# A change to a kernel

A Trainium2 kernel in raw Bass. Each change is traced through the code before it is run; then its result is given, and at the end why.

## The inputs

The reference program's inputs, by name, type and shape:

~~~text
L0_attn_x: float32 [32, 256, 128]
L0_attn_Wq: float32 [128, 128]
L0_attn_bq: float32 [128]
L0_attn_Wk: float32 [128, 128]
L0_attn_bk: float32 [128]
L0_attn_Wv: float32 [128, 128]
L0_attn_bv: float32 [128]
L0_attn_Wo: float32 [128, 128]
L0_attn_bo: float32 [128]
L0_attn_prior_lambda: float32 []
L0_ffn_gate_w: float32 [12, 128]
L0_ffn_expert_bias: float32 [12]
L0_ffn_w1: float32 [8, 256, 128]
L0_ffn_w2: float32 [8, 128, 256]
~~~

## The kernel

This version passes the check below. Parts that the changes do not touch are left out, as marked.

~~~python
from contextlib import ExitStack
import concourse.bass as bass
from concourse import mybir
F32 = mybir.dt.float32
F32R = mybir.dt.float32r
BF16 = mybir.dt.bfloat16
I32 = mybir.dt.int32
ALU = mybir.AluOpType
ACT = mybir.ActivationFunctionType
AX = mybir.AxisListType
P = 128
def wait(eng, sem, value):
    if not (isinstance(value, int) and value <= 0):
        eng.wait_ge(sem, value)
def alone(eng, waits_met):
    eng.sem_inc(waits_met, 1)
def bc(ap, axis, n):
    ap = ap.unsqueeze(axis)
    shape = list(ap.shape)
    shape[axis] = n
    return ap.broadcast_to(shape)
def build(nc, x, wq, bq, wk, bk, wv, bv, wo, bo, lam, gate, ebias, w1, w2, ident, tri, prior, out, reach):
    N, D = x.shape
    E = gate.shape[1]
    FE = w1.shape[1] // 256
    L = prior.shape[0]
    H, HD = 16, 8
    TILES = N // P
    NBATCH = N // L
    G, J = 4, 4
    KT = L // P
    QSCALE = float(HD) ** -0.5
    EPS = 1e-5
    LOWEST = -3.0e38
    SEG = ((0, 8), (8, 8), (16, 16), (32, 16), (48, 16), (0, 16), (16, 16), (32, 16), (48, 8), (56, 8))
    NSEG = len(SEG)
    HALF = 5
    TS = max(n for _, n in SEG)
    GS = 256
    groups = [(2 * n * P + FE * (GS - 1)) // GS for _, n in SEG]
    NG = max(groups)
    SLOTS = NG * GS
    FAR = float(8 * SLOTS)
    MAGIC = float(2 ** 23)
    WE = 1024
    RX, RY = 6, 4
    reach += reach % 2
    WIDE = 32 + 2 * reach
    assert reach <= L // 2 - 32
    def through(counts):
        total = [0]
        for c in counts:
            total.append(total[-1] + c)
        return total
    G0 = through(groups)
    T0 = through(n for _, n in SEG)
    K0 = through(n // 4 for _, n in SEG)
    PHASES = {2: (2, 3), 9: (3, 4), 14: (4, 5), 19: (5, 6), 25: (6, 7), 29: (7, 8)}
    ADDS = {-1: (0, 4, 8), 0: (1, 0, 4), 1: (1, 4, 8), NBATCH - 2: (7, 0, 4), NBATCH - 1: (7, 4, 8), NBATCH: (7, 8, 16)}
    for first, q in ((3, 2), (10, 3), (15, 4), (20, 5), (26, 6)):
        for i in range(4):
            ADDS[first + i] = (q, 4 * i, 4 * i + 4)
    def landed(q):
        return sum(32 * SEG[i][1] for i in range(q % 2, q + 1, 2))
    assert D == P and FE * 256 == w1.shape[1] and KT == 2 and G * J == H and E == 12 and FE == 8
    sizes = sorted(set(groups))
    xg_all = {(n, i): nc.dram_tensor(f"xg{n}_{i}", (n * GS, 2 * D), BF16).ap() for n in sizes for i in range(2)}
    yg_all = {(n, i): nc.dram_tensor(f"yg{n}_{i}", (n * GS + 16, D), F32).ap() for n in sizes for i in range(2)}
    kq_kept = nc.dram_tensor("kq_kept", (P, 4, L), BF16).ap()
    xg = [xg_all[n, q % 2] for q, n in enumerate(groups)]
    yg = [yg_all[n, q % 2] for q, n in enumerate(groups)]
    with ExitStack() as ctx:
        def sb(name, shape, dt=F32):
            return ctx.enter_context(nc.sbuf_tensor(name, shape, dt))
        def sem(name):
            return ctx.enter_context(nc.semaphore(name))
        x_all = sb("x_all", [P, TILES * D])
        big = sb("big", [P, 2 * TS * D])
        w1_f = big[:, 0:FE * 256].rearrange("p (e f) -> p e f", f=256)
        w2_f = big[:, FE * 256:].rearrange("p (e f) -> p e f", f=2 * D)
        y_back = big[:].rearrange("p (t c d) -> p t c d", c=2, d=D)
        probs = sb("probs", [P, 2, J, 2 * L])
        w_all = sb("w_all", [P, FE * WE], BF16)
        gate_t = sb("gate_t", [P, E])
        ebias_b = sb("ebias_b", [P, E])
        ident_f = sb("ident_f", [P, P])
        ident_h = sb("ident_h", [P, P], BF16)
        tri_f = sb("tri_f", [P, P])
        tri_h = sb("tri_h", [P, P], BF16)
# ... lines 90 to 113 left out
        tanh_gap = sb("tanh_gap", [P, TS])
        wts = sb("wts", [P, 4, 2, TS])
        z0 = sb("z0", [P, TS])
        z1 = sb("z1", [P, TS])
# ... lines 118 to 177 left out
        o_n = sb("o_n", [P, KT, D])
        o_hi = sb("o_hi", [P, L], BF16)
        o_lo = sb("o_lo", [P, L], BF16)
        o_b = sb("o_b", [P, KT, D])
        banks = ctx.enter_context(nc.psum_tensor("banks", [P, 8, 512], F32))
        x_in = [sem(f"x_in{s}") for s in range(HALF)]
        consts_in, w1_in, w2_in, gate_in, attn_in = (
            sem("consts_in"), sem("w1_in"), sem("w2_in"), sem("gate_in"), sem("attn_in"))
        zero_in = {k: sem(f"zero_in{k[0]}_{k[1]}") for k in xg_all}
        out_stored = sem("out_stored")
        pool_set, dve_set, pool_split, ffn_ready, tri_ready, attn_ready, attn_pool_ready = (
            sem("pool_set"), sem("dve_set"), sem("pool_split"), sem("ffn_ready"), sem("tri_ready"), sem("attn_ready"),
            sem("attn_pool_ready"))
        waits_met = sem("waits_met")
        R = {n: sem(f"r_{n}") for n in (
            "stats_done aggr_done eps_added rstd_done xn_ready xn_turned xtf_ready gate_done hi_done split_done "
            "step gap_ready tanh_ready weights_ready chosen_ready ranked_done ranks_read "
            "owners_ready slots_ready zero_added").split()}
        C = {n: sem(f"c_{n}") for n in (
            "up_done hi_ready lo_ready down_done y_ready").split()}
        scattered = [sem(f"scattered{i}") for i in range(2)]
        cols_in = [sem(f"cols_in{i}") for i in range(RX)]
        y_out = [sem(f"y_out{i}") for i in range(RY)]
        gathered = [sem(f"gathered{t}") for t in range(TS)]
        kq_in = [sem(f"kq_in{i}") for i in range(2)]
        kq_out = sem("kq_out")
        combined = sem("combined")
        A = {n: sem(f"a_{n}") for n in (
            "stats_done var_ready rstd_ready rstd_step norm_step xn_ready xn_turned xt_hi_ready xt_ready "
            "kq_done kq_hi_ready kq_ready v_done v_ready "
            "raw_done max_done max_step cols_ready cols_turned shift_ready "
            "st_done exp_done pv_done ot_ready ot_turned rden_step o_ready "
            "on_turned o_hi_ready o_ready2 proj_done biased x_added").split()}
        def tile_cols(t, n=1):
            return x_all[:, bass.ds(t * D, n * D)]
        block = ctx.enter_context(nc.Block())
        @block.sync
        def _(sp):
            x_tiles = x.rearrange("(n p) d -> p n d", p=P)
            xv = x_all[:].rearrange("p (n d) -> p n d", d=D)
            def load_x(q):
                t0, nt = SEG[q]
                sp.dma_start(xv[:, t0:t0 + nt, :], x_tiles[:, t0:t0 + nt, :]).then_inc(x_in[q], 16)
            load_x(0)
            sp.dma_start(ident_f[:], ident).then_inc(consts_in, 16)
            sp.dma_start(tri_f[:], tri).then_inc(consts_in, 16)
            sp.dma_start(gate_t[:], gate).then_inc(gate_in, 16)
            sp.dma_start(ebias_b[:], ebias.broadcast_to([P, E])).then_inc(gate_in, 16)
            def clear(n, i):
                sp.dma_start(xg_all[n, i].rearrange("(n p) c -> p n c", p=P),
                             bc(zeros[:], 1, 2 * n)).then_inc(zero_in[n, i], 16)
                sp.dma_start(yg_all[n, i][n * GS:n * GS + 16, :], zeros[0:16, :].bitcast(F32)).then_inc(zero_in[n, i], 16)
            load_x(1)
            sp.wait_ge(pool_set, 1)
            clear(sizes[0], 0)
# ... lines 233 to 247 left out
            def load_cols(q, g):
                n = G0[q] + g
                if g == 0:
                    sp.wait_ge(scattered[q % 2], landed(q))
                wait(sp, C["up_done"], n + 1 - RX)
                sp.dma_start_transpose(x_cols[:, n % RX], xg[q][g * GS:(g + 1) * GS, :]).then_inc(cols_in[n % RX], 16)
            def store_y(q, g):
                n = G0[q] + g
                if g == 0 and q >= 2:
                    sp.wait_ge(combined, T0[q - 1])
                wait(sp, C["y_ready"], n + 1)
                rows = yg[q][g * GS:(g + 1) * GS, :]
                sp.dma_start(rows.rearrange("(j p) d -> p j d", p=P), y_rows[:, n % RY]).then_inc(y_out[n % RY], 16)
            def store_out(q):
                t0, nt = SEG[q]
                sp.wait_ge(combined, T0[q + 1])
                sp.dma_start(out_tiles[:, t0:t0 + nt, :], xv[:, t0:t0 + nt, :]).then_inc(out_stored, 16)
            out_tiles = out.rearrange("(n p) d -> p n d", p=P)
            AHEAD = RX + 3
            def experts(q, begun=0):
                for g in range(groups[q] + AHEAD):
                    if begun <= g < groups[q]:
                        load_cols(q, g)
                    if g >= AHEAD:
                        store_y(q, g - AHEAD)
            def keep_rows(b):
                sp.wait_ge(A["kq_hi_ready"], b + 1)
                sp.wait_ge(A["kq_ready"], b + 1)
                wait(sp, kq_in[(b - 1) % 2], 96 * ((b - 1) // 2 + 1))
                for part, rows in enumerate((kq_hi, kq_lo)):
                    sp.dma_start(kq_kept[:, 2 * part:2 * part + 2, :], rows[:]).then_inc(kq_out, 16)
            def operand_rows(b):
                sp.wait_ge(kq_out, 32 * (b + 1))
                wait(sp, A["st_done"], 16 * (b - 1))
                for dst, which, parts in ((k_op, 1, (0, 0, 1)), (q_in, 0, (0, 1, 0))):
                    for r in range(3):
                        sp.dma_start(
                            dst[r::4, b % 2, :, :],
                            kq_kept[:, 2 * parts[r] + which, :].rearrange("(g i) c -> i g c", g=G)).then_inc(kq_in[b % 2], 16)
# ... lines 287 to 293 left out
            operand_rows(0)
            for b in range(-1, NBATCH - 2):
                if b in PHASES:
                    experts(PHASES[b][0], RX)
# ... lines 298 to 309 left out
            store_out(9)
            sp.wait_ge(out_stored, 16 * (NSEG - HALF))
        U, Y, GR, TF = (0, 1), (2, 3), 4, 7
        ST, MX, PV, M = (0, 1), (2, 3), (4, 5), (6, 7)
        RK = 256
        @block.tensor
        def _(pe):
            def turn_tokens(q, k):
                m = K0[q] + k
                wait(pe, R["xn_ready"], m + 1)
                wait(pe, R["xtf_ready"], m)
                for t in range(4):
                    mm = pe.transpose(banks[:, TF, bass.ts(t, P)], xn[:, 4 * k + t, :], ident_f[:])
                mm.then_inc(R["xn_turned"], 1)
            def gate_logits(q, k):
                m = K0[q] + k
                wait(pe, R["xtf_ready"], m + 1)
                if k == 0:
                    wait(pe, R["ranks_read"], q)
                for t in range(4):
                    mm = pe.matmul(banks[:, GR, bass.ts(4 * k + t, E)], xt_f[:, k % 2, bass.ts(t, P)], gate_t[:],
                                   start=True, stop=True)
                mm.then_inc(R["gate_done"], 1)
            def count_ranks(q):
                nt = SEG[q][1]
                wait(pe, R["chosen_ready"], q + 1)
                if q == 0:
                    pe.wait_ge(tri_ready, 1)
                pe.matmul(banks[:, GR, RK:RK + nt * E], tri_h[:], chosen[:, 0:nt * E], start=True, stop=False,
                          skip_group_check=True)
                for k in range(1, nt + 1):
                    mm = pe.matmul(banks[:, GR, RK + k * E:RK + (nt + 1) * E], ones_h[:],
                                   chosen[:, 0:(nt + 1 - k) * E], start=False, stop=k == nt, skip_group_check=True)
                mm.then_inc(R["ranked_done"], 1)
            def route(q):
                nk = SEG[q][1] // 4
                for k in range(nk):
                    turn_tokens(q, k)
                    if k >= 1:
                        gate_logits(q, k - 1)
                gate_logits(q, nk - 1)
                count_ranks(q)
            def load_owners(q, g):
                n = min(8, groups[q] - g)
                return nc.values_load_multi_w_load_instructions(
                    owner[0:1, q % 4, g:g + n], engines=[pe.engine], min_val=0, max_val=(FE - 1) * WE,
                    skip_runtime_bounds_check_because="owner is min(FE - 1) times WE")[1]
# ... lines 357 to 384 left out
            def experts(q, nxt=None):
                held = {}
                ng = groups[q]
                nk = SEG[nxt][1] // 4 if nxt else 0
                pe.wait_ge(R["owners_ready"], q + 1)
                for g in range(max(ng + 2, 18 if nk else 0)):
# ... lines 391 to 404 left out
            def banks_left(b):
                pe.wait_ge(A["exp_done"], 16 * b)
                pe.wait_ge(A["max_done"], 16 * b + 10 if b < NBATCH else 16 * b)
                pe.wait_ge(A["ot_ready"], 2 * b - 1)
                wait(pe, A["shift_ready"], 2 * b + 1 if b < NBATCH else 2 * b)
                wait(pe, A["biased"], b - 1)
            def banks_back(q, nxt=None):
                pe.wait_ge(C["hi_ready"], G0[q + 1])
                pe.wait_ge(C["y_ready"], G0[q + 1])
                if nxt:
                    pe.wait_ge(R["xtf_ready"], K0[nxt + 1])
                    pe.wait_ge(R["ranks_read"], nxt + 1)
            pe.wait_ge(consts_in, 32)
# ... lines 418 to 426 left out
            def turn_tokens_of(b):
                wait(pe, A["xn_ready"], b + 1)
                wait(pe, A["kq_ready"], b)
                wait(pe, A["biased"], b - 3)
                for t in range(KT):
                    mm = pe.transpose(banks[:, M[0], bass.ts(t, P)], a_xn[:, t, :], ident_f[:])
                mm.then_inc(A["xn_turned"], 1)
            def project(b):
                wait(pe, A["xt_ready"], b + 1)
                for which, w_hi, w_lo in ((0, wq_hi, wq_lo), (1, wk_hi, wk_lo)):
                    o = banks[:, M[0], bass.ts(which, L)]
                    pe.matmul(o, w_hi[:], a_xt_hi[:], start=True, stop=False)
                    pe.matmul(o, w_hi[:], a_xt_lo[:], start=False, stop=False)
                    mm = pe.matmul(o, w_lo[:], a_xt_hi[:], start=False, stop=True)
                mm.then_inc(A["kq_done"], 1)
            def raw_half(par, v, k):
                gp, qt, j = v // 8, v % 8 // 4, v % 4
                r, g = 32 * j, 2 * gp + k
                return pe.matmul(banks[:, MX[v % 2], bass.ts(k, L)],
                                 q_in[r:r + 32, par, g, bass.ts(qt, P)], k_op[r:r + 32, par, g, :],
                                 start=True, stop=True)
            def score_half(par, u, k):
                gp, kt, j = u // 8, u % 8 // 4, u % 4
                r, g = 32 * j, 2 * gp + k
                return pe.matmul(banks[:, ST[u % 2], bass.ts(k, L)], k_op[r:r + 32, par, g, bass.ts(kt, P)],
                                 q_op[r:r + 32, g, :], start=k == 0, stop=True, skip_group_check=True)
# ... lines 453 to 469 left out
            def add_band(bank, tile, r):
                i = 4 * tile + r
                c0, c1 = max(0, 32 * i - reach), min(L, 32 * i + 32 + reach)
                first = c0 - 32 * i + reach
                return pe.matmul(banks[32 * r:32 * r + 32, bank, :].rearrange("p (k c) -> p k c", k=2)[:, :, c0:c1],
                                 thirds[:], bc(band_parts[:, first:first + c1 - c0], 1, 2),
                                 start=False, stop=True, skip_group_check=True)
            def prior_to_scores(b, u0):
                for u in (u0, u0 + 1):
                    for r in range(4):
                        mm = add_band(ST[u % 2], u % 8 // 4, r)
                    mm.then_inc(A["st_done"], 1)
# ... lines 482 to 495 left out
            def turn_cols(b, par, gp):
                wait(pe, A["cols_ready"], 2 * b + gp + 1)
                o = banks[:, M[1], :].bitcast(BF16)
                for k in range(2):
                    for qt in range(KT):
                        mm = pe.transpose(o[:, bass.ts(2 * k + qt, P)],
                                          max_cols[:, gp, k, qt].rearrange("p j c -> p (j c)"), ident_h[:])
                mm.then_inc(A["cols_turned"], 1)
            def turn(b, par, ahead=True, main=True, behind=True):
                nxt = 1 - par
                for s in range(8):
# ... lines 507 to 531 left out
                    if s == 3:
                        if main:
                            weighted(b, par, 1)
                            wait(pe, A["v_ready"], min(b + 2, NBATCH))
                            turn_cols(b, par, 1)
                        if b + 2 < NBATCH:
                            project(b + 2)
                    if s == 4:
                        if main:
                            weighted(b, par, 2)
                        if behind:
                            wait(pe, A["ot_ready"], 2 * b)
                            wait(pe, A["o_ready2"], b - 1)
                            wait(pe, A["shift_ready"], 2 * b + 2 if main else 2 * b)
                            for qt in range(KT):
                                if qt == 1:
                                    wait(pe, A["kq_ready"], min(b + 3, NBATCH))
                                    wait(pe, A["biased"], b - 1)
                                for g in range(G):
# ... lines 551 to 553 left out
                    if s == 5:
                        if main:
                            weighted(b, par, 3)
                        if behind:
# ... lines 558 to 561 left out
                    if s == 6:
                        if main:
                            weighted(b, par, 4)
                        if behind:
# ... lines 566 to 572 left out
                    if s == 7:
                        if ahead:
# ... lines 575 to 577 left out
                            turn_cols(b + 1, nxt, 0)
                        if main:
                            weighted(b, par, 5)
            turn_tokens_of(0)
            project(0)
            turn(-1, 1, main=False, behind=False)
            turn(0, 0, behind=False)
            for b in range(1, NBATCH - 1):
                if b in PHASES:
                    q, nxt = PHASES[b]
# ... lines 588 to 590 left out
                turn(b, b % 2)
            turn(NBATCH - 1, 1, ahead=False)
            turn(NBATCH, 0, ahead=False, main=False)
            route(9)
            experts(8)
            experts(9)
        @block.scalar
        def _(act):
            def token_cols(q, k):
                m = K0[q] + k
                wait(act, R["xn_turned"], m + 1)
                wait(act, R["gate_done"], m - 1)
                act.activation(xt_f[:, k % 2, :], banks[:, TF, :], ACT.Copy).then_inc(R["xtf_ready"], 1)
            def weigh(q):
                wait(act, R["gap_ready"], q + 1)
                wait(act, R["weights_ready"], q)
                nt = SEG[q][1]
                act.activation(tanh_gap[:, 0:nt], gap[:, 0:nt], ACT.Tanh, scale=0.5).then_inc(R["tanh_ready"], 1)
            def route(q):
                for k in range(SEG[q][1] // 4):
                    token_cols(q, k)
                weigh(q)
            def silu(q, g):
                n = G0[q] + g
                wait(act, C["up_done"], n + 1)
                wait(act, C["lo_ready"], n - 2)
                act.activation(h_f[:, n % 3, :], banks[:, U[n % 2], :], ACT.Silu)
                wait(act, C["down_done"], n - 3)
                act.activation(h_hi[:, n % 4, :], banks[:, U[n % 2], :], ACT.Silu).then_inc(C["hi_ready"], 1)
            def take_y(q, g):
                n = G0[q] + g
                wait(act, C["down_done"], n + 1)
                wait(act, y_out[n % RY], 16 * (n // RY))
                act.activation(y_rows[:, n % RY].rearrange("p j d -> p (j d)"), banks[:, Y[n % 2], 0:GS],
                               ACT.Copy).then_inc(C["y_ready"], 1)
            def experts(q, nxt=None):
                ng = groups[q]
                nk = SEG[nxt][1] // 4 if nxt else 0
                for g in range(max(ng + 2, 17 if nk else 0)):
                    if g < ng:
                        silu(q, g)
                    if 2 <= g < ng + 2:
                        take_y(q, g - 2)
                    if 8 <= g < 8 + nk:
                        token_cols(nxt, g - 8)
                    if nk and g == 16:
                        weigh(nxt)
# ... lines 638 to 642 left out
            def token_cols_of(b):
                wait(act, A["xn_turned"], b + 1)
                wait(act, A["v_done"], b)
                act.activation(a_xt_hi[:], banks[:, M[0], 0:L], ACT.Copy).then_inc(A["xt_hi_ready"], 1)
            def high_part(b):
                wait(act, A["kq_done"], b + 1)
                wait(act, kq_out, 32 * b)
                for which in range(2):
                    i = act.activation(kq_hi[:, which, :], banks[:, M[0], bass.ts(which, L)], ACT.Identity,
                                       bias=bias_col[:, which:which + 1])
                i.then_inc(A["kq_hi_ready"], 1)
            def turn(b, par, ahead=True, main=True, behind=True):
                for s in range(8):
                    for u in (2 * s, 2 * s + 1):
                        if main:
                            q = u // 4
                            wait(act, A["st_done"], 16 * b + u + 1)
                            wait(act, A["pv_done"], 8 * b + 2 * q - 2)
                            act.activation(probs[:, q % 2, u % 4, :], banks[:, ST[u % 2], :],
                                           ACT.Exp).then_inc(A["exp_done"], 1)
                    if s == 2 and behind:
                        wait(act, A["pv_done"], 8 * b)
                        wait(act, A["ot_turned"], 2 * b - 2)
                        act.activation(ot_sb[:, 2:4, :].rearrange("p g c -> p (g c)"),
                                       banks[:, PV[1], :], ACT.Copy).then_inc(A["ot_ready"], 1)
                    if s == 2 and b + 2 < NBATCH:
                        token_cols_of(b + 2)
                    if s == 3 and b + 2 < NBATCH:
                        high_part(b + 2)
                    if s == 5 and behind:
                        wait(act, A["on_turned"], b)
                        wait(act, A["proj_done"], b - 1)
                        act.activation(o_hi[:], banks[:, M[1], 0:L], ACT.Copy).then_inc(A["o_hi_ready"], 1)
                    if s == 6 and main:
                        wait(act, A["pv_done"], 8 * b + 4)
                        wait(act, A["ot_turned"], 2 * b)
                        act.activation(ot_sb[:, 0:2, :].rearrange("p g c -> p (g c)"),
                                       banks[:, PV[0], :], ACT.Copy).then_inc(A["ot_ready"], 1)
            token_cols_of(0)
            high_part(0)
            turn(-1, 1, main=False, behind=False)
            turn(0, 0, behind=False)
            for b in range(1, NBATCH - 1):
                if b in PHASES:
                    experts(*PHASES[b])
                turn(b, b % 2)
            turn(NBATCH - 1, 1, ahead=False)
            turn(NBATCH, 0, ahead=False, main=False)
            route(9)
            experts(8)
            experts(9)
        @block.gpsimd
        def _(pool):
# ... lines 696 to 701 left out
            pool.iota(first_slot[:], pattern=[[GS, NG]], base=0, channel_multiplier=0,
                      allow_small_or_imprecise_dtypes=True)
            pool.iota(rank[:], pattern=[[-1, E]], base=E, channel_multiplier=0,
                      allow_small_or_imprecise_dtypes=True).then_inc(pool_set, 1)
            pool.memset(neg_half[:], -0.5)
            pool.memset(q_in[:], 0.0).then_inc(pool_set, 1)
            def token_root(q):
                pool.wait_ge(R["aggr_done"], q + 1)
                nt = SEG[q][1]
                pool.tensor_scalar(var_eps[:, 0:nt], meanvar[:, 0:nt, 1], EPS, 1.0, ALU.add,
                                   ALU.mult).then_inc(R["eps_added"], 1)
                pool.wait_ge(R["eps_added"], q + 1)
                pool.tensor_tensor(rstd[:, 0:nt], var_eps[:, 0:nt], neg_half[:, 0:nt],
                                   ALU.pow).then_inc(R["rstd_done"], 1)
            def scatter_rows(q, t0, t1):
                if t0 == 0:
                    pool.wait_ge(R["split_done"], K0[q + 1])
                    pool.wait_ge(R["slots_ready"], q + 1)
                    pool.wait_ge(zero_in[groups[q], q % 2], 32)
                    if q >= 2:
                        pool.wait_ge(C["up_done"], G0[q - 1])
                for t in range(t0, t1):
                    for c in range(2):
                        pool.indirect_dma_start(
                            xg[q], bass.IndirectOffsetOnAxis(slots[:, q % 4, c, t:t + 1], 0),
                            xs[:, q % 2, t, :], None, bounds_check=groups[q] * GS - 1,
                            oob_is_err=False).then_inc(scattered[q % 2], 16)
            def gather_rows(q, t0, t1):
                if t0 == 0:
                    for r in range(RY):
                        pool.wait_ge(y_out[r], 16 * ((G0[q + 1] - r + RY - 1) // RY))
                wait(pool, combined, T0[q] + t1 - TS)
                for t in range(t0, t1):
                    for c in range(2):
                        i = (T0[q] + t) % TS
                        pool.indirect_dma_start(
                            y_back[:, i, c, :], None, yg[q],
                            bass.IndirectOffsetOnAxis(slots[:, q % 4, c, t:t + 1], 0)).then_inc(gathered[i], 16)
            def attention_constants():
                n = [0]
                def done(ins):
                    n[0] += 1
                    ins.then_inc(pool_split, 1)
                    pool.wait_ge(pool_split, n[0])
                def split(hi, lo, src):
                    done(pool.tensor_copy(hi, src))
                    return pool.tensor_tensor(lo, src, hi, ALU.subtract)
                pool.memset(max_cols[:], 0.0)
                done(pool.memset(v_op[:], 0.0))
                pool.memset(v_op[:, :, :, :, HD:HD + 1], 1.0)
                pool.wait_ge(attn_in, 208)
                pool.wait_ge(dve_set, 3)
                split(wq_hi[:], wq_lo[:], wq_s[:])
                split(wk_hi[:], wk_lo[:], wstage[:, 1, :])
                split(wv_hi[:], wv_lo[:], wstage[:, 2, :])
                split(wo_hi[:], wo_lo[:], wstage[:, 3, :]).then_inc(attn_pool_ready, 1)
            def root(S, b, n, ve, rs, mv):
                wait(pool, S["var_ready"], b + 1)
                alone(pool, waits_met)
                pool.tensor_scalar(ve[:], mv[:, :, 1], EPS, 1.0, ALU.add, ALU.mult).then_inc(S["rstd_step"], 1)
                wait(pool, S["rstd_step"], b + 1)
                wait(pool, S["xn_ready"], b)
                pool.tensor_tensor(rs[:], ve[:], neg_half[:, 0:n], ALU.pow).then_inc(S["rstd_ready"], 1)
            def norm_apply(S, b, tile0, n, mv, rs, dst):
                wait(pool, S["var_ready"], b + 1)
                wait(pool, S["xn_turned"], b)
                pool.tensor_tensor(dst[:], tile_cols(tile0, n).rearrange("p (t d) -> p t d", d=D),
                                   bc(mv[:, :, 0], 2, D), ALU.subtract).then_inc(S["norm_step"], 1)
                wait(pool, S["norm_step"], b + 1)
                wait(pool, S["rstd_ready"], b + 1)
                pool.tensor_tensor(dst[:], dst[:], bc(rs[:], 2, D), ALU.mult).then_inc(S["xn_ready"], 1)
            def batch_norm(b):
                root(A, b, KT, a_var_eps, a_rstd, a_meanvar)
                norm_apply(A, b, KT * b, KT, a_meanvar, a_rstd, a_xn)
            def scatter_turns(q, b, nb=4):
                for i in range(SEG[q][1] // nb):
                    scatter_rows(q, nb * i, nb * i + nb)
                    if i % 2 == 0:
                        batch_norm(b + 3 + i // 2)
            def gather_turns(q, b, nb=4):
                for i in range(SEG[q][1] // nb):
                    gather_rows(q, nb * i, nb * i + nb)
                    if i % 2 == 0:
                        batch_norm(b + 3 + i // 2)
            def norm_turns(b0, b1):
                for b in range(b0, b1):
                    batch_norm(b + 3)
# ... lines 789 to 806 left out
            gather_turns(3, 9)
            scatter_turns(4, 11)
            norm_turns(13, 14)
            token_root(5)
            gather_turns(4, 14)
            scatter_turns(5, 16)
            norm_turns(18, 19)
            token_root(6)
            gather_turns(5, 19)
            scatter_turns(6, 21)
            norm_turns(23, 25)
            token_root(7)
            gather_turns(6, 25)
            scatter_turns(7, 27)
            token_root(8)
            gather_rows(7, 0, 16)
            scatter_rows(8, 0, 8)
            token_root(9)
            scatter_rows(9, 0, 8)
            gather_rows(8, 0, 8)
            gather_rows(9, 0, 8)
        @block.vector
        def _(dve):
            def norm_stats(S, b, tile0, n, st, mv):
                q = next(i for i in range(HALF) if SEG[i][0] + SEG[i][1] > tile0)
                dve.wait_ge(combined, T0[q] + tile0 + n - SEG[q][0])
                wait(dve, S["stats_done"], b)
                for t in range(n):
                    i = dve.bn_stats(st[:, t, :], tile_cols(tile0 + t))
                i.then_inc(S["stats_done"], 1)
                wait(dve, S["stats_done"], b + 1)
                wait(dve, S["xn_ready"], b)
                alone(dve, waits_met)
                for t in range(n):
                    i = dve.bn_aggr(mv[:, t, :], st[:, t, :])
                i.then_inc(S["var_ready"], 1)
            steps = [0]
            def link(ins):
                steps[0] += 1
                ins.then_inc(R["step"], 1)
                dve.wait_ge(R["step"], steps[0])
            def token_stats(q, k):
                t0 = SEG[q][0]
                if k == 0 and q < HALF:
                    dve.wait_ge(x_in[q], 16)
                if k == 0 and q >= HALF:
                    dve.wait_ge(A["x_added"], (t0 + SEG[q][1]) // KT)
                for t in range(4 * k, 4 * k + 4):
                    i = dve.bn_stats(stats[:, t, :], tile_cols(t0 + t))
                i.then_inc(R["stats_done"], 1)
            def token_moments(q):
                dve.wait_ge(R["stats_done"], K0[q + 1])
                wait(dve, R["xn_ready"], K0[q])
                for t in range(SEG[q][1]):
                    i = dve.bn_aggr(meanvar[:, t, :], stats[:, t, :])
                i.then_inc(R["aggr_done"], 1)
            def token_norm(q, k):
                m = K0[q] + k
                dve.wait_ge(R["rstd_done"], q + 1)
                wait(dve, R["xn_turned"], K0[q])
                for t in range(4 * k, 4 * k + 4):
                    i = dve.tensor_scalar(xn[:, t, :], tile_cols(SEG[q][0] + t), meanvar[:, t, 0:1],
                                          rstd[:, t:t + 1], ALU.subtract, ALU.mult)
                i.then_inc(R["xn_ready"], 1)
                if q >= 2:
# ... lines 872 to 878 left out
            def first_choice(q):
                nt = SEG[q][1]
                dve.wait_ge(R["gate_done"], K0[q + 1])
                link(dve.tensor_tensor(logits[:, 0:nt], banks[:, GR, 0:nt * E].rearrange("p (t e) -> p t e", e=E),
                                       bc(ebias_b[:], 1, nt), ALU.add))
                link(dve.tensor_reduce(top0[:, 0:nt], logits[:, 0:nt], AX.X, ALU.max))
                link(dve.tensor_tensor(eq[:, 0:nt], logits[:, 0:nt], bc(top0[:, 0:nt], 2, E), ALU.is_equal))
                link(dve.tensor_tensor(ranked[:, 0:nt], eq[:, 0:nt], bc(rank[:], 1, nt), ALU.mult))
                link(dve.tensor_reduce(first0[:, 0:nt], ranked[:, 0:nt], AX.X, ALU.max))
                link(dve.tensor_tensor(hot0[:, 0:nt], bc(rank[:], 1, nt), bc(first0[:, 0:nt], 2, E), ALU.is_equal))
            def second_choice(q):
                nt = SEG[q][1]
                link(dve.scalar_tensor_tensor(masked[:, 0:nt], hot0[:, 0:nt], LOWEST, logits[:, 0:nt], ALU.mult, ALU.add))
                link(dve.tensor_reduce(top1[:, 0:nt], masked[:, 0:nt], AX.X, ALU.max))
                wait(dve, R["tanh_ready"], q)
                dve.tensor_tensor(gap[:, 0:nt], top0[:, 0:nt], top1[:, 0:nt], ALU.subtract).then_inc(R["gap_ready"], 1)
                link(dve.tensor_tensor(eq[:, 0:nt], masked[:, 0:nt], bc(top1[:, 0:nt], 2, E), ALU.is_equal))
                link(dve.tensor_tensor(ranked[:, 0:nt], eq[:, 0:nt], bc(rank[:], 1, nt), ALU.mult))
                link(dve.tensor_reduce(first1[:, 0:nt], ranked[:, 0:nt], AX.X, ALU.max))
                link(dve.tensor_tensor(hot1[:, 0:nt], bc(rank[:], 1, nt), bc(first1[:, 0:nt], 2, E), ALU.is_equal))
                wait(dve, R["ranked_done"], q)
                dve.tensor_tensor(chosen[:, 0:nt * E].rearrange("p (t e) -> p t e", e=E), hot0[:, 0:nt], hot1[:, 0:nt],
                                  ALU.add).then_inc(R["chosen_ready"], 1)
            def weights(q):
                nt = SEG[q][1]
                dve.wait_ge(R["tanh_ready"], q + 1)
                dve.tensor_scalar(wts[:, q % 4, 0, 0:nt], tanh_gap[:, 0:nt], 0.25, 0.25, ALU.mult, ALU.add)
                dve.tensor_scalar(wts[:, q % 4, 1, 0:nt], tanh_gap[:, 0:nt], -0.25, 0.25, ALU.mult,
                                  ALU.add).then_inc(R["weights_ready"], 1)
                dve.wait_ge(R["weights_ready"], q + 1)
                dve.scalar_tensor_tensor(z0[:, 0:nt], first0[:, 0:nt], float(E - FE), wts[:, q % 4, 0, 0:nt], ALU.is_le, ALU.mult)
                link(dve.scalar_tensor_tensor(z1[:, 0:nt], first1[:, 0:nt], float(E - FE), wts[:, q % 4, 1, 0:nt],
                                              ALU.is_le, ALU.mult))
                link(dve.tensor_tensor(w_zero[:, 0:nt], z0[:, 0:nt], z1[:, 0:nt], ALU.add))
            def expert_bases(q):
                nt = SEG[q][1]
                dve.wait_ge(R["ranked_done"], q + 1)
                counts = banks[:, GR, RK + nt * E:RK + nt * E + FE]
                link(dve.tensor_scalar(n_shift[:], counts, 1.0 / GS, (GS - 1.0) / GS - 0.5 + 0.5 / GS,
                                       ALU.mult, ALU.add))
                link(dve.tensor_scalar(n_round[:], n_shift[:], MAGIC, None, ALU.add))
                link(dve.tensor_scalar(scan0[:, 4:], n_round[:], -MAGIC, float(GS), ALU.add, ALU.mult))
                link(dve.tensor_tensor(scan1[:, 4:], scan0[:, 4:], scan0[:, 3:3 + FE], ALU.add))
                link(dve.tensor_tensor(scan2[:, 4:], scan1[:, 4:], scan1[:, 2:2 + FE], ALU.add))
                link(dve.tensor_tensor(ends[:], scan2[:, 4:], scan2[:, 0:FE], ALU.add))
                dve.tensor_tensor(past[:], bc(first_slot[0:1, :], 2, FE), bc(ends[0:1, :], 1, NG), ALU.is_ge)
                link(dve.tensor_tensor(base[:, 0:FE], ends[:], scan0[:, 4:], ALU.subtract))
            def token_slots(q):
                link(dve.tensor_reduce(owner_f[:], past[:], AX.X, ALU.add))
                dve.tensor_scalar(owner[:, q % 4, 0:NG], owner_f[:], FE - 1.0, float(WE), ALU.min,
                                  ALU.mult).then_inc(R["owners_ready"], 1)
                nt = SEG[q][1]
                dve.tensor_tensor(slot_e[:, 0:nt], banks[:, GR, RK:RK + nt * E].rearrange("p (t e) -> p t e", e=E),
                                  bc(base[:], 1, nt), ALU.add).then_inc(R["ranks_read"], 1)
                dve.wait_ge(R["ranks_read"], q + 1)
                dve.tensor_tensor(pick0[:, 0:nt], slot_e[:, 0:nt], hot0[:, 0:nt], ALU.mult)
                link(dve.tensor_tensor(pick1[:, 0:nt], slot_e[:, 0:nt], hot1[:, 0:nt], ALU.mult))
                dve.tensor_reduce(slot0[:, 0:nt], pick0[:, 0:nt], AX.X, ALU.add)
                link(dve.tensor_reduce(slot1[:, 0:nt], pick1[:, 0:nt], AX.X, ALU.add))
                dve.tensor_scalar(slots[:, q % 4, 0, 0:nt], slot0[:, 0:nt], float(groups[q] * GS), None, ALU.min)
                dve.tensor_scalar(slots[:, q % 4, 1, 0:nt], slot1[:, 0:nt], float(groups[q] * GS), None,
                                  ALU.min).then_inc(R["slots_ready"], 1)
            def add_zero_experts(q, k):
                for t in range(4 * k, 4 * k + 4):
                    xt = tile_cols(SEG[q][0] + t)
                    i = dve.scalar_tensor_tensor(xt, xn[:, t, :], w_zero[:, t:t + 1], xt, ALU.mult, ALU.add)
                i.then_inc(R["zero_added"], 1)
            def route(q):
                nk = SEG[q][1] // 4
# ... lines 948 to 957 left out
                for k in range(nk):
                    add_zero_experts(q, k)
            def combine(q, t):
                n = T0[q] + t
                dve.wait_ge(gathered[n % TS], 32 * (n // TS + 1))
                dve.wait_ge(R["zero_added"], K0[q + 1])
                xt = tile_cols(SEG[q][0] + t)
                link(dve.scalar_tensor_tensor(xt, y_back[:, n % TS, 0, :], wts[:, q % 4, 0, t:t + 1], xt,
                                              ALU.mult, ALU.add))
                dve.scalar_tensor_tensor(xt, y_back[:, n % TS, 1, :], wts[:, q % 4, 1, t:t + 1], xt,
                                         ALU.mult, ALU.add).then_inc(combined, 1)
            def low_part(q, g):
                n = G0[q] + g
                dve.wait_ge(C["hi_ready"], n + 1)
                wait(dve, C["down_done"], n - 3)
                dve.tensor_tensor(h_lo[:, n % 4, :], h_f[:, n % 3, :], h_hi[:, n % 4, :],
                                  ALU.subtract).then_inc(C["lo_ready"], 1)
            def experts(q, nxt=None):
                ng = groups[q]
                nk = SEG[nxt][1] // 4 if nxt else 0
                for g in range(max(ng, 19 + nk if nk else 0)):
                    if g < ng:
                        low_part(q, g)
# ... lines 981 to 999 left out
            def done(ins):
                n[0] += 1
                ins.then_inc(dve_set, 1)
                dve.wait_ge(dve_set, n[0])
            wv4 = w_all[:].rearrange("p (e c) -> p e c", c=WE)
            def first_weights():
                dve.wait_ge(w1_in, 16)
                done(dve.tensor_copy(wv4[:, :, 0:256], w1_f))
                dve.tensor_tensor(wv4[:, :, 256:512], w1_f, wv4[:, :, 0:256],
                                  ALU.subtract).then_inc(ffn_ready, 1)
            def second_weights():
                dve.wait_ge(w2_in, 16)
                done(dve.tensor_copy(wv4[:, :, 512:768], w2_f))
                dve.tensor_tensor(wv4[:, :, 768:1024], w2_f, wv4[:, :, 512:768],
                                  ALU.subtract).then_inc(ffn_ready, 1)
                dve.wait_ge(attn_in, 208)
                dve.tensor_scalar(wq_s[:], wstage[:, 0, :], QSCALE, None, ALU.mult).then_inc(dve_set, 1)
                n[0] += 1
            def attention_constants():
                dve.tensor_scalar(bias_col[:, 0:1], bias_col[:, 0:1], QSCALE, None, ALU.mult)
                iv = ident_f[:].rearrange("p (j c) -> p j c", c=32)
                done(dve.tensor_reduce(k_rows[:, 0:1], iv[:, :, 3:8:4], AX.XY, ALU.add))
                dve.tensor_copy(k_op[:].rearrange("p b g c -> p (b g c)"),
                                k_rows[:, 0:1].broadcast_to([P, 2 * G * L]))
                dve.tensor_scalar(prior_f[:], prior_f[:], lam_b[:, 0:1], None, ALU.mult)
                done(dve.tensor_reduce(thirds_f[:], ident_f[0:96, :].rearrange("p (j c) -> p c j", c=32), AX.X, ALU.add))
                dve.tensor_copy(thirds[:], thirds_f[:])
                done(dve.tensor_scalar(band[:], band[:], lam_b[0:96, 0:1], None, ALU.mult))
                done(dve.tensor_copy(band_parts[:], band[:]))
                done(dve.tensor_tensor(band[:], band[:], band_parts[:], ALU.subtract))
                dve.tensor_copy(band_parts[32:64, :], band[32:64, :])
                done(dve.tensor_copy(band_parts[64:96, :], band[64:96, :]))
                dve.tensor_tensor(band_parts[64:96, :], band[64:96, :], band_parts[64:96, :],
                                  ALU.subtract).then_inc(attn_ready, 1)
# ... lines 1034 to 1045 left out
            MX, M = (2, 3), (6, 7)
            def batch_stats(b):
                norm_stats(A, b, KT * b, KT, a_stats, a_meanvar)
            def maxima(b, v):
                gp, qt, j = v // 8, v % 8 // 4, v % 4
                wait(dve, A["raw_done"], 16 * b + v + 1)
                wait(dve, A["max_done"], 16 * b + v - 1)
                if v % 8 == 0:
                    wait(dve, A["cols_ready"], 2 * b + gp - 1)
                alone(dve, waits_met)
                for k in range(2):
                    i = dve.tensor_tensor_reduce(dump[:, 2 * (v % 2) + k, :], banks[:, MX[v % 2], bass.ts(k, L)],
                                                 prior_f[:, qt, :], 1.0, LOWEST, ALU.add, ALU.max,
                                                 row_max[:, gp, k, qt, j:j + 1])
                i.then_inc(A["max_done"], 1)
            def columns(b, gp):
                wait(dve, A["max_done"], 16 * b + 8 * gp + 8)
                wait(dve, A["cols_turned"], 2 * b + gp - 1)
                rm = row_max[:, gp].rearrange("p k t j -> p (k t) j")
                mc = max_cols[:, gp].rearrange("p k t j c -> p (k t) j c")
                hi, lo = mc[:, :, :, 3], mc[:, :, :, 7]
                dve.tensor_scalar(hi, rm, -1.0, None, ALU.mult).then_inc(A["max_step"], 1)
                wait(dve, A["max_step"], 2 * b + gp + 1)
                dve.scalar_tensor_tensor(lo, rm, -1.0, hi, ALU.mult, ALU.subtract).then_inc(A["cols_ready"], 1)
            def merge(b, par, gp):
                wait(dve, A["cols_turned"], 2 * b + gp + 1)
                dve.wait_ge(kq_in[par], 96 * (b // 2 + 1))
                wait(dve, A["st_done"], 16 * b - 8 + 8 * gp)
                two = slice(2 * gp, 2 * gp + 2)
                dve.tensor_tensor(q_op[:, two, :].rearrange("p g c -> p (g c)"),
                                  banks[:, M[1], :].bitcast(BF16)[:, 0:2 * L],
                                  q_in[:, par, two, :].rearrange("p g c -> p (g c)"), ALU.add).then_inc(A["shift_ready"], 1)
            def token_low(b):
                wait(dve, A["xt_hi_ready"], b + 1)
                dve.tensor_tensor(a_xt_lo[:], banks[:, M[0], 0:L], a_xt_hi[:], ALU.subtract).then_inc(A["xt_ready"], 1)
            def low_part_of(b):
                wait(dve, A["kq_hi_ready"], b + 1)
                for which in range(2):
                    i = dve.scalar_tensor_tensor(kq_lo[:, which, :], banks[:, M[0], bass.ts(which, L)],
                                                 bias_col[:, which:which + 1], kq_hi[:, which, :], ALU.add, ALU.subtract)
                i.then_inc(A["kq_ready"], 1)
            def turn(b, par, ahead=True, main=True, behind=True):
                nxt = 1 - par
                q, t0, t1 = ADDS.get(b, (0, 0, 0))
                for s in range(8):
                    rb, v = (b, 2 * s + 10) if s < 3 else (b + 1, 2 * s - 6)
                    raws = main if s < 3 else ahead
                    if s == 6 and behind:
                        wait(dve, A["o_hi_ready"], b)
                        wait(dve, A["proj_done"], b - 1)
                        dve.tensor_tensor(o_lo[:], banks[:, M[1], 0:L], o_hi[:],
                                          ALU.subtract).then_inc(A["o_ready2"], 1)
                    if raws:
                        maxima(rb, v)
                    if s == 3 and main:
                        merge(b, par, 1)
                    if s == 7 and ahead:
                        merge(b + 1, nxt, 0)
                    if raws:
                        maxima(rb, v + 1)
                    if s == 2 and main:
                        columns(b, 1)
                    if s == 2 and b + 2 < NBATCH:
                        token_low(b + 2)
                    if s == 3 and b + 2 < NBATCH:
                        low_part_of(b + 2)
                    if s == 1 and ahead:
                        wait(dve, A["v_done"], b + 2)
                        for t in range(KT):
                            i = dve.tensor_tensor(v_op[:, nxt, t, :, 0:HD],
                                                  banks[:, M[1], bass.ts(t, P)].rearrange("p (h d) -> p h d", d=HD),
                                                  bv_b[:].rearrange("p (h d) -> p h d", d=HD), ALU.add)
                        i.then_inc(A["v_ready"], 1)
                    if s == 4 and behind:
                        for qt in range(KT):
                            wait(dve, A["ot_turned"], 2 * (b - 1) + qt + 1)
                            wait(dve, A["on_turned"], b - 1)
                            ov = banks[:, M[1 - qt], :].rearrange("p (h c) -> p h c", c=32)
                            dve.reciprocal(rden[:, qt, :], ov[:, :, HD]).then_inc(A["rden_step"], 1)
                            wait(dve, A["rden_step"], 2 * (b - 1) + qt + 1)
                            dve.tensor_tensor(o_n[:, qt, :].rearrange("p (h d) -> p h d", d=HD), ov[:, :, 0:HD],
                                              bc(rden[:, qt, :], 2, HD), ALU.mult).then_inc(A["o_ready"], 1)
                    if s == 5 and b + 3 < NBATCH:
                        batch_stats(b + 3)
                    if s == 6 and ahead:
                        columns(b + 1, 0)
                    if s == 7 and behind:
                        wait(dve, A["proj_done"], b)
                        wait(dve, A["x_added"], b - 1)
                        for t in range(KT):
                            i = dve.tensor_tensor(o_b[:, t, :], banks[:, M[0], bass.ts(t, P)], bo_b[:], ALU.add)
                        i.then_inc(A["biased"], 1)
                        wait(dve, A["biased"], b)
                        xt = tile_cols(KT * (b - 1), KT)
                        dve.tensor_tensor(xt, xt, o_b[:].rearrange("p t d -> p (t d)"),
                                          ALU.add).then_inc(A["x_added"], 1)
                    for t in range(t0, t1):
                        if s == (4 if main else 2) + (t - t0) // (2 if t1 - t0 > 4 else 1):
                            combine(q, t)
            combine(0, 0)
            combine(0, 1)
            batch_stats(0)
            combine(0, 2)
            combine(0, 3)
            batch_stats(1)
            token_low(0)
            low_part_of(0)
            turn(-1, 1, main=False, behind=False)
            turn(0, 0, behind=False)
            for b in range(1, NBATCH - 1):
                if b in PHASES:
                    experts(*PHASES[b])
                turn(b, b % 2)
            turn(NBATCH - 1, 1, ahead=False)
            turn(NBATCH, 0, ahead=False, main=False)
            route(9)
            experts(8)
            experts(9)
            for t in range(8):
                combine(8, t)
            for t in range(8):
                combine(9, t)
def kernel(**inputs):
    import numpy as np
    import concourse.bacc as bacc
    from concourse.bass_utils import run_bass_kernel_spmd
    def f32(name):
        return np.asarray(inputs[name])
    x = f32("L0_attn_x")
    B, L, D = x.shape
    w1, w2 = f32("L0_ffn_w1"), f32("L0_ffn_w2")
    FE, F, _ = w1.shape
# ... lines 1178 to 1199 left out
    args = [nc.dram_tensor(f"in_{k}", v.shape, mybir.dt.from_np(v.dtype), kind="ExternalInput").ap()
            for k, v in arrays.items()]
    out = nc.dram_tensor("out", (B * L, D), F32, kind="ExternalOutput").ap()
# ... lines 1203 to 1207 left out
~~~

## The check

Each version is built for the chip and then run in the instruction-level simulator with its race detector on. The run must end, and the outputs must be finite and agree with the reference within bounds. A version can fail by a data race, a semaphore race, a deadlock, NaN or inf, wrong values, a read of memory that it has not written, or a refusal by the build. The simulator fills memory that was never written with NaN and refuses most reads of bytes that still belong to an earlier tile. The race detector takes semaphore waits and drains, with what follows from them, as order. Queue order serves between TensorE's matmuls and transposes, except in the row-tile case below; on another engine it does not order a compute instruction's write after an earlier compute instruction's read, whatever the distance. It also counts as data races, when nothing orders them, two engines on one PSUM bank and 32-partition quadrant, reads included; two matmuls from different row tiles of one tiling mode into one bank and quadrant; and two Pool instructions in which different Q7 cores both read or both write the same 16 partitions, the cores being counted from each operand's start partition. A wait on an engine's compute instruction covers its earlier compute instructions. Most reads of SBUF or PSUM bytes last written under another tensor's name are refused, padding included.

## Change 1, to the kernel above

~~~diff
--- before.py
+++ after.py
@@ -44,6 +44,7 @@
     MAGIC = float(2 ** 23)
     WE = 1024
     RX, RY = 6, 4
+    LAG = 2
     reach += reach % 2
     WIDE = 32 + 2 * reach
     assert reach <= L // 2 - 32
@@ -56,10 +57,6 @@
     T0 = through(n for _, n in SEG)
     K0 = through(n // 4 for _, n in SEG)
     PHASES = {2: (2, 3), 9: (3, 4), 14: (4, 5), 19: (5, 6), 25: (6, 7), 29: (7, 8)}
-    ADDS = {-1: (0, 4, 8), 0: (1, 0, 4), 1: (1, 4, 8), NBATCH - 2: (7, 0, 4), NBATCH - 1: (7, 4, 8), NBATCH: (7, 8, 16)}
-    for first, q in ((3, 2), (10, 3), (15, 4), (20, 5), (26, 6)):
-        for i in range(4):
-            ADDS[first + i] = (q, 4 * i, 4 * i + 4)
     def landed(q):
         return sum(32 * SEG[i][1] for i in range(q % 2, q + 1, 2))
     assert D == P and FE * 256 == w1.shape[1] and KT == 2 and G * J == H and E == 12 and FE == 8
@@ -202,6 +199,7 @@
         kq_in = [sem(f"kq_in{i}") for i in range(2)]
         kq_out = sem("kq_out")
         combined = sem("combined")
+        first_added = sem("first_added")
         A = {n: sem(f"a_{n}") for n in (
             "stats_done var_ready rstd_ready rstd_step norm_step xn_ready xn_turned xt_hi_ready xt_ready "
             "kq_done kq_hi_ready kq_ready v_done v_ready "
@@ -726,6 +724,16 @@
                             xg[q], bass.IndirectOffsetOnAxis(slots[:, q % 4, c, t:t + 1], 0),
                             xs[:, q % 2, t, :], None, bounds_check=groups[q] * GS - 1,
                             oob_is_err=False).then_inc(scattered[q % 2], 16)
+            def add_row(q, t, c):
+                n = T0[q] + t
+                xt = tile_cols(SEG[q][0] + t)
+                if c == 0:
+                    wait(pool, gathered[n % TS], 32 * (n // TS + 1))
+                    wait(pool, R["zero_added"], K0[q + 1])
+                else:
+                    pool.wait_ge(first_added, n + 1)
+                pool.scalar_tensor_tensor(xt, y_back[:, n % TS, c, :], wts[:, q % 4, c, t:t + 1], xt,
+                                          ALU.mult, ALU.add).then_inc(combined if c else first_added, 1)
             def gather_rows(q, t0, t1):
                 if t0 == 0:
                     for r in range(RY):
@@ -737,6 +745,12 @@
                         pool.indirect_dma_start(
                             y_back[:, i, c, :], None, yg[q],
                             bass.IndirectOffsetOnAxis(slots[:, q % 4, c, t:t + 1], 0)).then_inc(gathered[i], 16)
+                        if q < NSEG - 2 and t >= LAG:
+                            add_row(q, t - LAG, c)
+                if q < NSEG - 2 and t1 == SEG[q][1]:
+                    for t in range(t1 - LAG, t1):
+                        for c in range(2):
+                            add_row(q, t, c)
             def attention_constants():
                 n = [0]
                 def done(ins):
@@ -1086,7 +1100,6 @@
                 i.then_inc(A["kq_ready"], 1)
             def turn(b, par, ahead=True, main=True, behind=True):
                 nxt = 1 - par
-                q, t0, t1 = ADDS.get(b, (0, 0, 0))
                 for s in range(8):
                     rb, v = (b, 2 * s + 10) if s < 3 else (b + 1, 2 * s - 6)
                     raws = main if s < 3 else ahead
@@ -1139,14 +1152,7 @@
                         xt = tile_cols(KT * (b - 1), KT)
                         dve.tensor_tensor(xt, xt, o_b[:].rearrange("p t d -> p (t d)"),
                                           ALU.add).then_inc(A["x_added"], 1)
-                    for t in range(t0, t1):
-                        if s == (4 if main else 2) + (t - t0) // (2 if t1 - t0 > 4 else 1):
-                            combine(q, t)
-            combine(0, 0)
-            combine(0, 1)
             batch_stats(0)
-            combine(0, 2)
-            combine(0, 3)
             batch_stats(1)
             token_low(0)
             low_part_of(0)
~~~

### Trace

1. Hunks in order.
 - `LAG = 2` is a new constant.
 - The `ADDS` table goes.
 - `first_added` is a new semaphore.
 - `add_row(q, t, c)` appears on Pool. It reads `y_back`, `wts` and `x_all`, writes `x_all`, waits on `gathered`, `zero_added` or `first_added`, and increments `first_added` or `combined`.
 - `gather_rows` calls it two tiles behind the gathers for q < 8, with a tail when `t1 == SEG[q][1]`.
 - The Vector turn loses its `ADDS.get` line and its `combine` loop. The four opening `combine(0, ..)` calls go.
 - `combine(8, t)` and `combine(9, t)` stay on Vector.

2. Is every tile still added once? The old calls were q=0 tiles 0-3 explicitly and 4-7 at b=-1, q=1 at b=0 and 1, q=2..6 in fours, and q=7 as 0-4, 4-8, 8-16. All q < 8 were therefore covered by removed calls.
 - For q=3, call (0,4): t=2 adds tile 0 and t=3 adds tile 1.
 - Call (4,8) adds 2..5, call (8,12) adds 6..9, and call (12,16) adds 10..13. The tail then adds 14 and 15.
 - T0 is 0, 8, 16, 32, 48, 64, 80, 96, 112, 120, 128, so `combined` passes n+1 exactly at tile n. None is doubled or missed.

3. Read after write inside a tile. `c == 0` waits for `gathered[n % TS]` at 32*(n//TS+1), the full count of both gathers. For n=32 that is slot 0 at 96, after three rounds. It also waits for `zero_added` at K0[q+1], which covers the Vector write of the tile. `w_zero` is built from `wts`, so `wts` is written by then too. `c == 1` waits for `first_added >= n + 1`, so it reads the finished first sum. The Trainium skill warns that consecutive Pool instructions do not order different cores; here the semaphore wait stands between them, and every operand starts at partition 0 anyway.

4. Reuse of `y_back`. `gather_rows(3, 0, 4)` waits for `combined` at 32+4-16=20, so n=16..19 in slots 0..3 are added. Since `combined` rises on the second add, the first add's read is covered. For q=8 the wait is 112+8-16=104, for n=96..103 in slots 0..7. For q=9 it is 112, covering slots 8..15. Every such count is issued earlier on Pool, so it can be reached.

5. `combined` now has two incrementing engines. Could a Vector increment for q=8 stand in for a Pool increment of q=7 at `store_out(7)` or at the wait of 112? Between `gather_rows(7, 0, 16)` and `gather_rows(8, 0, 8)` Pool runs `token_root(9)`, which does `pool.wait_ge(R["eps_added"], q + 1)` on an instruction issued after all q=7 adds. That completes them before any q=8 gather is issued, and `combine(8, 0)` needs that gather. The first 112 increments are Pool's alone, all ordered before the Vector ones.

6. Vector's removed waits are `gathered`, `zero_added`, and the implicit own-engine order with the adds. What needed them?
 - `wts[:, q % 4]` and `slots[:, q % 4]` are rewritten by q+4 while Pool or its DMAs may read q.
 - q=4 over q=0, at b=9: turn 8 ran `batch_stats(11)`, tile 22, n=2, waiting for `combined` 16+24-16=24, above 8.
 - q=5 over q=1, at b=14: `batch_stats(16)` waited for 34, above 16.
 - q=6 over q=2, at b=19: batch 21 waited for 44, above 32.
 - q=7 over q=3, at b=25: batch 27 waited for 56, above 48.
 - q=8 over q=4, at b=29: batch 31 waited for 64, exactly T0[5].
 - q=9 over q=5 needs 80, and no batch statistics remain. In `route(9)`, `token_norm` waits for `rstd_done` 10, whose Pool instruction follows all adds to q=7. Normalised tokens feed the gate, so `weights(9)` and `token_slots(9)` come later.
 - The same Pool adds waited on `gathered`, so slot reads by the gathers are covered along with `owner` reads on the tensor queue, through `y_out`.

7. `x_all` between Pool and Vector. `norm_stats` waits for `combined` up to its own tiles, for example 2 for batch 0 and 4 for batch 1. The later `x_added` write of batch b-1 follows those waits. In the second half, `token_stats(5)` waits for `x_added` 8, and its Vector accesses precede `zero_added`; Pool writes afterwards. Pool's earlier `norm_apply` read of the same tiles precedes its own `norm_step` wait, so Pool's write after read is ordered. `store_out` waits for `combined` at T0[q+1].

8. DRAM reuse: `store_y(q)` waits for `combined` at T0[q-1]. For q=4 that is 48-16=32, meaning q=2 is fully added, and each add waited for its gathers. `yg` is safe.

9. Deadlock. Pool now blocks inside gathers, and Vector blocks in `batch_stats` on Pool.
 - `gather_turns(3, 9)` holds `batch_norm(12)` and (13), tiles 24..27, needing `combined` up to 28; q=2 reached 32 earlier on Pool.
 - `gather_turns(4, 14)`: batches 17 and 18 need at most 38, with 48 already issued.
 - `gather_turns(5, 19)`: batches 22 and 23 need 48, issued.
 - `gather_turns(6, 25)`: batches 28 and 29 need 60, with 64 issued.
 - `gather_rows(7, 0, 16)` needs `zero_added` of q=7, done by Vector in `experts(6, 7)`, and y of q=7 from b=29, whose routing of q=8 needs `token_root(8)`, placed before it on Pool.
 - Nothing cycles in this printed part.

10. The opening Pool order (left-out lines 789 to 806) decides whether batch 1, needing `combined` 4, could be normed on Pool between halves of `gather_rows(0, ..)`. With LAG 2, a call (0,4) adds only two tiles. Those lines are left out and no fault can be read from them.

11. Legality. Pool already runs `tensor_scalar`, `tensor_tensor` and `pow`. The new operands are all SBUF and fp32, with a [P,1] scalar, and none lies in PSUM. The Trainium skill does not say that `scalar_tensor_tensor` is barred from this engine. Its error note on start partitions concerns SBUF inputs that differ, and these all start at 0. One more semaphore on the visible total fits.

12. Values: the order of the two additions per tile is unchanged, in fp32, and the zero-expert term still comes first.

13. Weighing: no printed line yields a race, a miscounted semaphore or a cycle. The riskiest new access is Pool's read of `wts` and the gather's read of `slots` for q=5 against Vector's rewrite for q=9, closed by `dve.wait_ge(R["rstd_done"], q + 1)`. The remaining doubts are the unseen opening Pool order and builder acceptance of the Pool operation. The forecast is a pass.

Verdict before the run: it passes the check (chance of passing: 75 in 100).

### Result

The version was refused by the build.

~~~text
ValueError: I-28493: Engine Pool is invalid for TensorScalarPtr instruction. Must be DVE. A scalar_tensor_tensor runs only on the Vector engine (DVE), and the compiler refuses the program. Use nc.vector.scalar_tensor_tensor
  line 692, in build: @block.gpsimd
  line 811, in _: gather_rows(0, 2, 8)
  line 749, in gather_rows: add_row(q, t - LAG, c)
  line 735, in add_row: pool.scalar_tensor_tensor(xt, y_back[:, n % TS, c, :], wts[:, q % 4, c, t:t + 1], xt,
~~~

## Trying a fix

The message says Pool cannot run the `pool.scalar_tensor_tensor` in `add_row`; change 1 introduced that line. Step 11 named builder acceptance of it but forecast acceptance. The repair needs an operation that Pool already runs here: `tensor_tensor` with `bc`, as in `norm_apply`. One product scales both rows of a tile in place in `y_back`. A new count `scaled` is to stand between it and the add, because the race detector takes no queue order between these two Pool instructions. Moving the adds to Vector would undo the change. The message also shows `gather_rows(0, 2, 8)`, so an earlier call likely ends at tile 2. Under change 1 that call adds nothing, while `batch_stats(0)` needs `combined` at 2. If `batch_norm(0)` likely stands between the calls, Pool waits on itself. Ending every call with its own adds closes that too.

~~~diff
--- before.py
+++ after.py
@@ -201,4 +201,5 @@
         combined = sem("combined")
         first_added = sem("first_added")
+        scaled = sem("scaled")
         A = {n: sem(f"a_{n}") for n in (
             "stats_done var_ready rstd_ready rstd_step norm_step xn_ready xn_turned xt_hi_ready xt_ready "
@@ -731,8 +732,11 @@
                     wait(pool, gathered[n % TS], 32 * (n // TS + 1))
                     wait(pool, R["zero_added"], K0[q + 1])
+                    pool.tensor_tensor(y_back[:, n % TS, :, :], y_back[:, n % TS, :, :],
+                                       bc(wts[:, q % 4, :, t], 2, D), ALU.mult).then_inc(scaled, 1)
+                    pool.wait_ge(scaled, n + 1)
                 else:
                     pool.wait_ge(first_added, n + 1)
-                pool.scalar_tensor_tensor(xt, y_back[:, n % TS, c, :], wts[:, q % 4, c, t:t + 1], xt,
-                                          ALU.mult, ALU.add).then_inc(combined if c else first_added, 1)
+                pool.tensor_tensor(xt, y_back[:, n % TS, c, :], xt,
+                                   ALU.add).then_inc(combined if c else first_added, 1)
             def gather_rows(q, t0, t1):
                 if t0 == 0:
@@ -746,8 +750,8 @@
                             y_back[:, i, c, :], None, yg[q],
                             bass.IndirectOffsetOnAxis(slots[:, q % 4, c, t:t + 1], 0)).then_inc(gathered[i], 16)
-                        if q < NSEG - 2 and t >= LAG:
+                        if q < NSEG - 2 and t >= t0 + LAG:
                             add_row(q, t - LAG, c)
-                if q < NSEG - 2 and t1 == SEG[q][1]:
-                    for t in range(t1 - LAG, t1):
+                if q < NSEG - 2:
+                    for t in range(max(t0, t1 - LAG), t1):
                         for c in range(2):
                             add_row(q, t, c)
~~~

Both operations now have a form that Pool already runs. The product waits for both gathers, the adds wait for `scaled` and `first_added`, and a slot's next gather waits for `combined`, which follows all three. Each call adds exactly the tiles it gathers, so the counts still reach 112 on Pool. The product may round before the add. The remaining risk is the left-out opening order and some Pool against Vector access that the refusal hid; a pass is likelier than not. Chance of passing: 77 in 100.

The patched version failed with a data race.

~~~text
RaceCondition: Single-core race (core 0)
WRITE(a_stats) without proper synchronization with prior op READ(a_stats) which is DVE instruction #304, but this WRITE is only synchronized with DVE instructions through #303.
Prior Instruction I-31712 : DVE BNStatsAggregate out=[dt.float32@a_meanvar_set:[[4, 128], [1, 2]]] in=[dt.float32@a_stats_set:[[12, 128], [1, 6]]] 
Current Instruction I-31716 : DVE BNStats wait:S[a_stats_done]>=1 out=[dt.float32@a_stats_set:[[12, 128], [1, 6]]] in=[dt.float32@x_all_set+256:[[8192, 128], [1, 128]]] 
~~~

### A second try, on top of the first

The first fault is gone: the build accepts the Pool operations, and a race that the refusal hid now shows. `bn_aggr` of `norm_stats` reads `a_stats` (Vector #304), and the next batch's `bn_stats` overwrites it after only `wait(dve, S["stats_done"], b)`. That count, 1 in the message, rises on the last `bn_stats`, #303, before the read. Queue order does not order that write on Vector. The `combine(0, 2)` and `combine(0, 3)` calls that change 1 removed between `batch_stats(0)` and `batch_stats(1)` waited on a later Vector instruction through `link`, which covered the read. The repair waits for the aggregate itself: `var_ready` at `b`, which also implies the old `stats_done` count. In the printed Vector turn, the other own-engine reuses keep waits such as `max_done`, `cols_ready`, `on_turned` and `x_added`.

~~~diff
--- before.py
+++ after.py
@@ -849,5 +849,5 @@
                 q = next(i for i in range(HALF) if SEG[i][0] + SEG[i][1] > tile0)
                 dve.wait_ge(combined, T0[q] + tile0 + n - SEG[q][0])
-                wait(dve, S["stats_done"], b)
+                wait(dve, S["var_ready"], b)
                 for t in range(n):
                     i = dve.bn_stats(st[:, t, :], tile_cols(tile0 + t))
~~~

The last `bn_aggr` of a batch raises `var_ready`, so waiting for `b` orders all earlier reads of `a_stats` before the next write. The awaited increment comes from an earlier Vector instruction whose own waits already exist, so no cycle is added, and the number of waits stays the same. The remaining risk is another reuse that the removed `link` waits ordered silently, or a left-out Pool order that blocks; neither shows in the printed lines. Chance of passing: 77 in 100.

The patched version passed the check.

The run confirms both repairs together, though not on a chip: Pool takes the `tensor_tensor` forms, and `var_ready` closes the reuse of `a_stats`. The patch cures the fault. Ending each call with its own adds rests on a guess at left-out lines, no run tested it alone, and it gives up the two-tile lag between calls. The first cause's "Step 11 named builder acceptance" is false: step 13 names it.

## Why change 1 failed

The deciding rule is the builder's, and comes from its message: a `scalar_tensor_tensor` belongs to the Vector engine, whatever the memory, dtype and shape of its operands. Before the change it stood in `combine` as a `dve.` call.

The second rule is the check's: on Vector, queue order does not order a write after an earlier read. The `link` inside `combine` had supplied a wait on a later Vector instruction.

On a chip. The build refuses this version, so no program exists and nothing reaches a chip.

The trace in hindsight. Step 11 went wrong. It listed `tensor_scalar`, `tensor_tensor` and `pow` as what Pool already runs, then passed a different operation because it knew of no ban on it. In the printed code of the passing kernel every `scalar_tensor_tensor` is a `dve.` call, so nothing supported the move. Step 13 kept builder acceptance only as a remaining doubt.

Step 6 lists Vector's removed waits but leaves out `dve.wait_ge(R["step"], steps[0])` inside `link`. It then follows only `wts`, `slots` and `owner`, and never reaches `a_stats`. Step 13's "no printed line yields a race" rests on the same omission, and the first run of the tries refuted it. The patched version waits for `S["var_ready"]` in `norm_stats` instead of `S["stats_done"]`.

Step 9 understates one count: before `gather_turns(6, 25)` Pool has issued 80 increments of `combined`, not 64. Its comparison with 60 stands.

To carry over. When a change moves an instruction to another engine, look for that same instruction already running on that engine, and treat its absence as an open risk. When a block is removed, list the waits inside its helpers too, such as `link`, and see which buffer reuse they ordered.
